# A change to a kernel

A Trainium2 kernel in raw Bass. Each change is traced through the code before it is run; then its result is given, and at the end why.

## The inputs

From the reference program:

~~~python
kernel_name = 'mk_flamingo_gated_d4_seqx_r4_e1ae16'
~~~

The reference program's inputs, by name, type and shape:

~~~text
x: float32 [8, 256, 256]
ctx_1024: float32 [8, 77, 256]
mask_BxS2_bf1: bool [8, 77]
g_xattn: float32 [4]
g_ffn: float32 [4]
L0_xattn_fm_w: float32 [16, 16]
L0_xattn_fm_b: float32 [16]
L0_xattn_fc_w: float32 [256, 512]
L0_xattn_fc_b: float32 [256]
L0_ffn_weight: float32 [256, 256]
L1_xattn_Wq: float32 [256, 256]
L1_xattn_bq: float32 [256]
L1_xattn_Wk: float32 [256, 256]
L1_xattn_bk: float32 [256]
L1_xattn_Wv: float32 [256, 256]
L1_xattn_bv: float32 [256]
L1_ffn_W1: float32 [1024, 256]
L1_ffn_b1: float32 [1024]
L1_ffn_W2: float32 [256, 1024]
L1_ffn_b2: float32 [256]
L2_xattn_wq_w: float32 [256, 256]
L2_xattn_wq_b: float32 [256]
L2_xattn_wk_w: float32 [256, 256]
L2_xattn_wk_b: float32 [256]
L2_xattn_wv_w: float32 [256, 256]
L2_xattn_wv_b: float32 [256]
L2_xattn_wo_w: float32 [256, 256]
L2_xattn_wo_b: float32 [256]
L2_ffn_router_w: float32 [8, 256]
L2_ffn_w1: float32 [8, 256, 1024]
L2_ffn_w2: float32 [8, 1024, 256]
L3_xattn_W1: float32 [256, 256]
L3_xattn_b1: float32 [256]
L3_xattn_W2: float32 [256, 256]
L3_xattn_b2: float32 [256]
L3_xattn_gamma: float32 [256]
L3_xattn_beta: float32 [256]
L3_ffn_weights: float32 [256, 256]
L3_ffn_scale: float32 [256]
L3_ffn_bias: float32 [256]
~~~

## The kernel

This version passes the check below. Parts that the changes do not touch are left out, as marked.

~~~python
B, S, D = 8, 256, 256
P = 128
CH = D // P
TT = B * S // P
TB = S // P
KEYS = 77
NK = B * KEYS
HALF = NK // 2
HEADS = 16
HG = 4
GR = HEADS // HG
GK = HG * KEYS
FF = 4 * D
E = 8
# ... lines 15 to 19 left out
WIDE = 28
MIXED_AT = (5, 9, 13, 17, 21, 25)
MIXED = len(MIXED_AT)
MT = WIDE + MIXED
# ... lines 24 to 31 left out
def build(nc, a, out, phases=8):
# ... lines 33 to 39 left out
    AX = mybir.AxisListType
    ctx = ExitStack()
    with ctx:
# ... lines 43 to 54 left out
            def past(self, n):
                return n + (self.base + 1)
# ... lines 57 to 62 left out
        class Chain:
            def __init__(self, eng, s, base=0):
                self.eng, self.s, self.base, self.n = eng, s, base, 0
            def step(self, ins):
                self.n += 1
                ins.then_inc(self.s.sem, 1)
            def settle(self):
                self.eng.wait_ge(self.s.sem, self.s.past(self.base + self.n))
            def link(self, ins):
                self.step(ins)
                self.settle()
# ... lines 74 to 144 left out
        xn = [sb(f"xn{i}", [P, TB, D]) for i in range(2)]
        xnT = [sb(f"xnT{i}", [P, CH, S]) for i in range(2)]
        wk = [sb(f"wk{i}", [P, 4, S]) for i in range(2)]
        ptall = sb("ptall", [P, 2 * HG * S + 304])
        pt = [ptall[0:KEYS, i * HG * S:(i + 1) * HG * S] for i in range(2)]
# ... lines 150 to 188 left out
        rwT = sb("rwT", [P, CH, E])
        lg = [sb(f"lg{i}", [P, TB, E]) for i in range(2)]
# ... lines 191 to 194 left out
        iota = sb("iota", [P, P + 4 * TT + MT])
        rown = sb("rown", [P, MT], i32)
        dest = sb("dest", [P, MT + MIXED], i32)
        gate2 = sb("gate2", [P, TT, 2])
        eid = sb("eid", [P, OWNERS], i32)
        xsb = [xn[0][:, 0, :], xn[0][:, 1, :], xn[1][:, 0, :]]
        xTb = [v.rearrange("p (c s) -> p c s", c=CH) for v in (xnT[0][:, 0, :], xnT[0][:, 1, :], xnT[1][:, 0, :])]
        tilew = ptall[:, 0:CH * FF].rearrange("p (v c n) -> p v c n", v=2, c=CH)
        hidT = [w[:, :, :].rearrange("p c s -> p (c s)") for w in wk]
# ... lines 204 to 206 left out
        xeT = post[2].rearrange("p (c s) -> p c s", c=CH)
# ... lines 208 to 228 stand in the diff
        acc_d = nc.dram_tensor("token_sum", [B * S + P, D], f32).ap()
# ... lines 230 to 232 left out
        def column(j):
            return MIXED_AT.index(j) if j in MIXED_AT else MIXED + j - sum(m < j for m in MIXED_AT)
        def owner(j, unit=0):
            return WIDE + UNITS * MIXED_AT.index(j) + unit if j in MIXED_AT else column(j) - MIXED
        def scattered(j):
            return 16 * sum(2 if i in MIXED_AT else 1 for i in range(j % 3, j + 1, 3))
        def landed(j):
            return 16 * (min(j // 3 + 1, (MT + 2 - j % 3) // 3) + j // 3)
# ... lines 241 to 292 left out
        rt_v = counted("rt_v")
        rt_a = counted("rt_a")
        rt_p = counted("rt_p")
        routed = counted("routed")
        inv_h = sem("inv_h")
        inv_q = sem("inv_q")
        s_kd = sem("s_kd")
        inv_v = counted("inv_v")
        inv_p = counted("inv_p")
        inv_s = counted("inv_s")
# ... lines 303 to 336 left out
        inv_d = sem("inv_d")
# ... lines 338 to 341 left out
        rt_t = counted("rt_t")
        rt_n = counted("rt_n")
        inv_b = counted("inv_b")
# ... lines 345 to 351 stand in the diff
            return E * EW + n * EW
# ... lines 353 to 360 left out
        xT5 = [wk[0][:, CH * h:CH * h + CH, :].rearrange("p c s -> p (c s)").rearrange("p (t c s) -> p t c s", t=TB, c=CH)
               for h in (1, 0, 0, 0)]
        def l5_cols(b):
            return bank(3)[:, 320 + TB * E * b:320 + TB * E * (b + 1)] if b < B // 2 else bank(3)[:, 0:TB * E]
        def top_kb(q, p):
            return kb[p] if q else kb_first[p]
        def top_wk(q, p, c):
            return wk[p][:, CH * (q % 2) + c, :] if q else wq[p][:, c, :]
# ... lines 369 to 378 left out
        def _(sp):
# ... lines 380 to 382 left out
            for dst, key in ((lower, "lower"), (iota, "iota"), (hsel, "hsel"), (cols, "cols")):
# ... lines 384 to 406 left out
            if phases >= 6:
# ... lines 408 to 415 left out
                for e in range(E):
# ... lines 417 to 434 left out
                for e in range(5, E):
# ... lines 436 to 440 left out
                sp.wait_ge(rt_v.sem, rt_v.past(GATED))
# ... lines 442 to 447 left out
                for u in range(3):
                    sp.wait_ge(s_st[(MT - 3 + u) % 3], scattered(MT - 3 + u))
# ... lines 450 to 463 left out
        def _(gp):
# ... lines 465 to 504 left out
            def lx_normal(b, j):
                i = GR * b + j
                gp.wait_ge(s_rd[0].sem, s_rd[0].past(i + 1))
                nc.gpsimd.tensor_tensor(flat(soft[j]), flat(soft[j]), rden[i % 2][:, :].unsqueeze(2)
                                        .broadcast_to([P, 8, KEYS]), ALU.mult).then_inc(sm_s.sem, 1)
# ... lines 510 to 546 left out
            if phases >= 4:
# ... lines 548 to 592 left out
                def top_shift(i):
# ... lines 594 to 596 left out
                    nc.gpsimd.tensor_tensor(dv, dv, mx[u][:, :].unsqueeze(2).broadcast_to([P, TB * HG, KEYS]),
                                            ALU.subtract).then_inc(sc_d.sem, 1)
                    if i + 2 < N4:
                        top_pads(u)
                def top_keys(q, p, c):
# ... lines 602 to 607 left out
                    src = k2[:, c, at:at + KEYS].unsqueeze(1).broadcast_to([P, 8, KEYS])
                    sel = hsel[:, 4:12].unsqueeze(2).broadcast_to([P, 8, KEYS])
                    nc.gpsimd.tensor_tensor(d2, src, sel, ALU.mult).then_inc(kb_s[4].sem, 1)
                def top_bias(q, p):
                    gp.wait_ge(nrm[4].sem, nrm[4].past(2 * q + p + 1))
                    two = x[:, 4 * q + 2 * p:4 * q + 2 * p + 2, :]
                    nc.gpsimd.tensor_tensor(two, two, gb[:, 1:2, :].broadcast_to([P, TB, D]), ALU.add
                                            ).then_inc(xb_s[4].sem, 1)
                def top_norm(i):
# ... lines 617 to 621 left out
                    nc.gpsimd.tensor_tensor(pv, pv, rden[u][:, :].unsqueeze(2).broadcast_to([P, TB * HG, KEYS]),
# ... lines 623 to 669 left out
                        l5_scale(B // 2)
            if phases >= 5:
# ... lines 672 to 677 stand in the diff
                for j in range(MT + 6):
                    if j < MT:
                        at = column(j)
                        gp.wait_ge(m_xp.sem, m_xp.past(max(j - 2, 0)))
                        gp.indirect_dma_start(xsb[j % 3], None, xs_d,
# ... lines 683 to 696 stand in the diff
                        gp.wait_ge(m_ys.sem, m_ys.past(i + 1))
                        if i:
                            gp.wait_ge(s_st[(i - 1) % 3], scattered(i - 1))
                        if i in MIXED_AT:
                            gp.indirect_dma_start(acc_d, bass.IndirectOffsetOnAxis(ap=dest[:, at:at + 1], axis=0),
                                                  ysb[u], None, compute_op=ALU.add).then_inc(s_st[u], 16)
                            gp.wait_ge(s_st[u], scattered(i) - 16)
                            gp.indirect_dma_start(acc_d, bass.IndirectOffsetOnAxis(ap=dest[:, MT + at:MT + at + 1], axis=0),
                                                  ysb[u], None, compute_op=ALU.add).then_inc(s_st[u], 16)
                        else:
                            gp.indirect_dma_start(acc_d, bass.IndirectOffsetOnAxis(ap=dest[:, at:at + 1], axis=0),
                                                  ysb[u], None, compute_op=ALU.add).then_inc(s_st[u], 16)
            def post_beta(b):
                two = x[:, TB * b:TB * b + TB, :]
                gp.wait_ge(n7, B + b + 1)
                nc.gpsimd.tensor_tensor(two, two, betg.unsqueeze(1).broadcast_to([P, TB, D]), ALU.add).then_inc(bet7, 1)
            def post_scaled(b):
# ... lines 714 to 717 left out
                nc.gpsimd.tensor_tensor(xb[p], xa[p], bc3[:, 0:1, :].broadcast_to([P, TB, D]), ALU.mult).then_inc(xb7, 1)
# ... lines 719 to 733 left out
        def _(ac):
            for s in seeds:
                ac.sem_inc(s, 1)
            ac.sem_inc(s_seeded, 1)
            def copy(dst, src):
                return nc.scalar.activation(dst, src, ACT.Copy)
# ... lines 740 to 750 left out
            def post_norm(dst, src, scale, shift):
                for t in range(TB):
                    ins = nc.scalar.activation(dst[:, t, :], src[:, t, :], ACT.Identity, bias=shift[:, t:t + 1],
                                               scale=scale[:, t, :])
# ... lines 755 to 767 left out
            def lx_features(b, r):
# ... lines 769 to 772 left out
                nc.scalar.activation(wk[p][:, :, :].rearrange("p (u r) s -> p u r s", r=2)[:, :, r, :],
                                     bank(2 + r).rearrange("p (u s) -> p u s", u=2), ACT.Exp, bias=cols[:, 0:1]
                                     ).then_inc(q_s[0].sem, 1)
            def lx_exp(b, j):
                ac.wait_ge(sc_r[0].sem, sc_r[0].past(GR * b + j + 1))
                nc.scalar.activation(soft[j][:, :, :], soft[j][:, :, :], ACT.Exp, scale=1.0 / 16).then_inc(ex_s[0].sem, 1)
# ... lines 779 to 833 left out
            def mid_norm_f(b):
# ... lines 835 to 838 left out
                post_norm(xn[p], rows2(b), rs_l[p], nm_l[p]).then_inc(fn, 1)
            def mid_turned_f(b):
# ... lines 841 to 844 left out
                copy(xnT[p][:, :, :].rearrange("p c s -> p (c s)"), bank(0)).then_inc(fk, 1)
# ... lines 846 to 866 left out
            def mid_exp(b):
                p = b % 2
                ac.wait_ge(ab, b + 1)
                nc.scalar.activation(pa[p], pa[p], ACT.Exp, scale=1.0 / 16).then_inc(ae, 1)
# ... lines 871 to 913 left out
            if phases >= 4:
# ... lines 915 to 931 left out
                def l5_turned(b):
# ... lines 933 to 935 left out
                    copy(xnT[b % 2][:, :, :].rearrange("p c s -> p (c s)"), bank(2 + 5 * (b % 2))).then_inc(xts[5].sem, 1)
# ... lines 937 to 945 left out
                def top_total(q, n):
                    p, row, total, mean, square = moments(q, n)
                    ac.wait_ge(done[3].sem, done[3].past(TT))
                    nc.scalar.activation(junk, row, ACT.Copy, accum_out=total).then_inc(gge, 1)
# ... lines 950 to 953 left out
                def top_turned(q, sides=range(2)):
                    for p in sides:
# ... lines 956 to 960 left out
                        copy(xnT[p][:, :, :].rearrange("p c s -> p (c s)"), bank((4 if q else 2) + p)).then_inc(xts[4].sem, 1)
                def top_queries(q, p):
# ... lines 963 to 969 left out
                    for m in range(CH):
                        src = bank((4 if q else 2) + p)[:, m * S:(m + 1) * S]
                        nc.scalar.activation(top_wk(q, p, m), src, ACT.Identity,
                                             bias=cols[:, 12 + m:13 + m], scale=-0.25).then_inc(q_s[4].sem, 1)
                def top_scores(i):
# ... lines 975 to 980 left out
                    nc.scalar.activation(topv8[u][:, :, 0:KEYS].rearrange("p (t h) k -> p t h k", t=TB),
                                         score_banks(i)[:, :, 0:GK].rearrange("p t (h k) -> p t h k", h=HG),
                                         ACT.Copy).then_inc(sc_r[4].sem, 1)
# ... lines 984 to 1005 left out
                def top_turned_probs(i):
# ... lines 1007 to 1009 left out
                    nc.scalar.activation(pt[i % 2][:, :].rearrange("p (u n) -> p u n", u=2), ps[2][0:KEYS, :, :],
                                         ACT.Copy).then_inc(pt_s[4].sem, 1)
# ... lines 1012 to 1104 left out
            if phases >= 5:
                for b in range(B // 2 + 1, B):
                    l5_turned(b - 1)
                    l5_norm(b)
                l5_turned(B - 1)
# ... lines 1110 to 1122 stand in the diff
                    ac.wait_ge(m_h.sem, m_h.past(j + 1))
                    if j >= 2:
# ... lines 1125 to 1127 left out
                def result(j):
# ... lines 1129 to 1133 left out
                    nc.scalar.activation(ysb[j % 3], bank(4)[:, 0:D], ACT.Copy, scale=gslot[:, at:at + 1]
                                         ).then_inc(m_ys.sem, 1)
                for j in range(MT + 1):
                    if j < MT:
# ... lines 1138 to 1141 left out
            def post_relu(b):
# ... lines 1143 to 1148 left out
                for m in range(CH):
                    ins = nc.scalar.activation(wk[p][:, m, :], bank(4)[:, m * S:(m + 1) * S], ACT.Relu,
# ... lines 1151 to 1170 left out
            def post_turned7(b):
# ... lines 1172 to 1175 left out
                nc.scalar.activation(xnT[p][:, :, :].rearrange("p c s -> p (c s)"), bank(0), ACT.Copy, scale=1.0 / 16
# ... lines 1177 to 1228 left out
        def _(ve):
# ... lines 1230 to 1393 left out
            def mid_most(b):
                p = b % 2
                ve.wait_ge(gn, b + 1)
                nc.vector.tensor_reduce(sm[:, :, 0, b], xng[p], AX.X, ALU.max, apply_absolute_value=True).then_inc(gm, 1)
# ... lines 1398 to 1444 left out
            if phases >= 4:
# ... lines 1446 to 1458 left out
                def drop_least(i):
# ... lines 1460 to 1464 left out
                    nc.vector.tensor_reduce(mx[u][:, :], topv8[u][:, :, 0:KEYS], AX.X, ALU.min)
# ... lines 1466 to 1526 left out
                def l5_pick(b):
# ... lines 1528 to 1530 left out
                    if b:
# ... lines 1532 to 1553 stand in the diff
                for k in range(B + 11):
                    if 1 <= k < B:
# ... lines 1556 to 1606 left out
                    top_last(p)
                    l5_stats(B - 2 + p)
# ... lines 1609 to 1633 stand in the diff
                                                ALU.mult, ALU.add))
                c5.link(nc.vector.tensor_scalar(raw, raw, MAGIC, None, ALU.add))
                c5.link(nc.vector.tensor_scalar(til[:, :, 4:12], raw2, MAGIC, None, ALU.subtract))
# ... lines 1637 to 1639 left out
                c5.link(nc.vector.tensor_scalar(wide, ends[:, 0, :], float(WIDE), None, ALU.min))
                c5.step(nc.vector.tensor_scalar(edge, wide, float(P), float(P * MIXED), ALU.mult, ALU.add))
                c5.link(nc.vector.scalar_tensor_tensor(narrow, wide, -float(UNITS), ends[:, 1, :], ALU.mult, ALU.add))
                c5.step(nc.vector.tensor_scalar(off[:, 0:8], edge[:, 3:11], -1.0, None, ALU.add))
# ... lines 1644 to 1651 stand in the diff
                past_wide, by_expert = (v.rearrange("p (q e) -> p q e", e=E) for v in (hit, cumo))
                c5.link(nc.vector.tensor_tensor(past_wide, by_expert, edge[:, 4:12].unsqueeze(1)
                                                .broadcast_to([P, 2 * TT, E]), ALU.is_ge))
                c5.link(nc.vector.tensor_tensor(past_wide, past_wide, jump.unsqueeze(1)
                                                .broadcast_to([P, 2 * TT, E]), ALU.mult))
                c5.link(nc.vector.tensor_tensor(cumo, cumo, hit, ALU.add))
                c5.link(nc.vector.tensor_tensor(hit, cumo, oh, ALU.mult))
                c5.link(nc.vector.tensor_reduce(where, hit.rearrange("p (q e) -> p q e", e=E), AX.X, ALU.add))
                c5.link(nc.vector.tensor_scalar(rr, where, 1.0 / P, -(P - 1) / (2.0 * P), ALU.mult, ALU.add))
# ... lines 1661 to 1693 stand in the diff
                    c5.step(nc.vector.tensor_tensor(past[:, at:at + n, :],
                                                    iota[:, 0:n].unsqueeze(2).broadcast_to([P, n, E - 1]),
                                                    stop[:, 4:11].unsqueeze(1).broadcast_to([P, n, E - 1]), ALU.is_ge))
                c5.settle()
                c5.link(nc.vector.tensor_reduce(ef, past, AX.X, ALU.add))
                c5.link(nc.vector.tensor_copy(eid[:, :], ef))
                ve.sem_inc(routed.sem, 1)
                def tile_weights(j, v):
# ... lines 1702 to 1705 left out
                    e = ve.value_load(eid[0:1, at:at + 1], min_val=0, max_val=E - 1)
# ... lines 1707 to 1710 left out
                def unit_copy(dst, j, g, at):
                    e = ve.value_load(eid[0:1, owner(j, g):owner(j, g) + 1], min_val=0, max_val=E - 1)
# ... lines 1713 to 1725 left out
                def unit_second(j):
                    unit_copy(unit_w2, j, 1, E * EW).then_inc(m_w2.sem, 1)
                def units_second(j):
                    ve.wait_ge(m_h.sem, m_h.past(j + 1))
                    for g in range(2, UNITS):
                        ins = unit_copy(unit_w[g - 2], j, g, E * EW)
# ... lines 1732 to 1734 left out
                    nc.vector.tensor_copy(hidT[j % 2].rearrange("p (v n) -> p v n", v=2), ps[3][:, :, :]
                                          ).then_inc(m_tc.sem, 1)
# ... lines 1737 to 1759 stand in the diff
                    c5.step(nc.vector.tensor_copy(gate2[:, :, 1], cum2))
                    c5.link(nc.vector.tensor_scalar(rr, pos, float(CAP), gates[:, 6:7], ALU.is_le, ALU.mult))
                    c5.step(nc.vector.tensor_tensor(gsent.rearrange("p (k t) -> p t k", k=2), gate2[:, :, :],
                                                    rr.rearrange("p (t k) -> p t k", k=2), ALU.mult))
                    assert c5.n == GATED
                for j in range(MT):
# ... lines 1766 to 1776 left out
                    nc.vector.tensor_copy(xTb[j % 3], bank(5)[:, 0:D].rearrange("p (c s) -> p c s", c=CH)
# ... lines 1778 to 1783 stand in the diff
            for dst, k in ((gamg, 0), (betg, 1)):
                nc.vector.tensor_scalar(dst, bc3[:, k, :], gates[:, 3:4], None, ALU.mult).then_inc(g7, 1)
            nc.vector.tensor_scalar(w3f, w3f, 0.0, 2.0, ALU.is_ge, ALU.mult).then_inc(w8p, 1)
# ... lines 1787 to 1789 left out
            nc.vector.tensor_tensor(w3f, w3f, bc3[:, 2:3, :].broadcast_to([P, CH, D]), ALU.mult).then_inc(w8p, 1)
# ... lines 1791 to 1793 left out
            def row_parts(dst, row, done, n):
# ... lines 1795 to 1798 left out
                nc.vector.tensor_tensor(row, row, hi, ALU.subtract).then_inc(p16, 1)
# ... lines 1800 to 1803 left out
                nc.vector.tensor_tensor(row, row, mid, ALU.subtract).then_inc(p16, 1)
# ... lines 1805 to 1820 left out
            def post_soft(b):
# ... lines 1822 to 1826 left out
                nc.vector.tensor_reduce(mx[p][:, 0:TB], sv, AX.X, ALU.max, negate=True).then_inc(sb7, 1)
# ... lines 1828 to 1857 left out
            def post_gated(b):
# ... lines 1859 to 1861 left out
                n = own_v.mark(nc.vector.tensor_tensor(ya[p], ya[p], gamg.unsqueeze(1).broadcast_to([P, TB, D]),
# ... lines 1863 to 1938 left out
        def _(pe):
            pe.wait_ge(s_seeded, 1)
            hot = ones[:, :].bitcast(bf16)
            def warm(n, b):
                for _ in range(n):
                    nc.tensor.matmul(bank(b)[:, 0:2 * P], hot[:, 0:P], hot, start=True, stop=True)
# ... lines 1945 to 2135 left out
            def mid_flip_f(b, k):
# ... lines 2137 to 2142 left out
                flip(bank(0), xn[b % 2]).then_inc(ft, 1)
# ... lines 2144 to 2245 left out
            if phases >= 4:
# ... lines 2247 to 2257 left out
                def top_queries(q, p):
                    pe.wait_ge(xts[4].sem, xts[4].past(2 * q + p + 1))
                    for m in range(CH):
                        for c in range(CH):
                            ins = nc.tensor.matmul(bank((4 if q else 2) + p)[:, m * S:(m + 1) * S], w2q[:, c, m * P:(m + 1) * P],
                                                   xnT[p][:, c, :], start=c == 0, stop=c == CH - 1)
# ... lines 2264 to 2272 left out
                def l5_logits_half(b):
# ... lines 2274 to 2276 left out
                    for t in range(TB):
                        for c in range(CH):
                            ins = nc.tensor.matmul(l5_cols(b)[:, t * E:(t + 1) * E], xT5[b][:, t, c, :], rwT[:, c, :],
                                                   start=c == 0, stop=c == CH - 1)
                    ins.then_inc(lg_p.sem, 1)
                def top_scores(i):
# ... lines 2283 to 2300 left out
                    for t in range(TB):
# ... lines 2302 to 2304 left out
                        ins = nc.tensor.matmul(dst.rearrange("p (h k) -> p h k", h=HG), identb[:, :],
                                               mrow[:, at:at + KEYS].unsqueeze(1).broadcast_to([P, HG, KEYS]),
                                               start=False, stop=True)
                    ins.then_inc(sc_p[4].sem, 1)
                def top_probs(i):
                    q, j = (i + 1) // ITEMS + 1, (i + 1) % ITEMS
                    pe.wait_ge(pt_s[4].sem, pt_s[4].past(i))
                    if N4 - 9 <= i < N4 - 1:
                        warm(14, 4)
# ... lines 2314 to 2342 left out
                def l5_logits(b):
# ... lines 2344 to 2346 left out
                    for t in range(TB):
                        for c in range(CH):
                            ins = nc.tensor.matmul(bank(3)[:, t * E:(t + 1) * E], xnT[b % 2][:, c, t * P:(t + 1) * P],
                                                   rwT[:, c, :], start=c == 0, stop=c == CH - 1)
# ... lines 2351 to 2363 stand in the diff
                    pe.wait_ge(sc_r[4].sem, sc_r[4].past(min(k + 2, N4)))
# ... lines 2365 to 2427 left out
                for k in range(N4 + 4):
# ... lines 2429 to 2441 left out
                    if 2 <= k < N4 + 2:
# ... lines 2443 to 2447 left out
                        if k == N4:
                            warm(8, 2)
# ... lines 2450 to 2461 left out
            if phases >= 5:
# ... lines 2463 to 2466 left out
                        l5_count(c)
# ... lines 2468 to 2488 stand in the diff
                pe.wait_ge(routed.sem, routed.past(1))
                warm(20, 3)
                pe.wait_ge(s_we, 2 * E * 16)
                def rows_t(j):
                    pe.wait_ge(s_ld[j % 3], landed(j))
                    pe.wait_ge(m_xs.sem, m_xs.past(j))
                    for c in range(CH):
                        ins = nc.tensor.transpose(bank(5)[:, c * P:(c + 1) * P], xsb[j % 3][:, c * P:(c + 1) * P],
                                                  ident[:, :])
                    ins.then_inc(m_xp.sem, 1)
                def first(j):
                    pe.wait_ge(m_xs.sem, m_xs.past(j + 1))
# ... lines 2501 to 2506 stand in the diff
                                ins = nc.tensor.matmul(ps[j % 2][:, v, k * P:(k + 1) * P],
# ... lines 2508 to 2511 left out
                def second(j):
                    pe.wait_ge(m_g.sem, m_g.past(j + 1))
                    pe.wait_ge(m_ys.sem, m_ys.past(j))
                    e = pe.value_load(eid[0:1, owner(j):owner(j) + 1], min_val=0, max_val=E - 1)
                    for k in range(FF // P):
                        ins = nc.tensor.matmul(bank(4)[:, 0:D], hidT[j % 2][:, k * P:(k + 1) * P],
                                               experts[:, bass.ds(e * EW + (E * EW + k * D), D)], start=k == 0,
                                               stop=k == FF // P - 1)
                    ins.then_inc(m_y.sem, 1)
                def first_mixed(j):
# ... lines 2522 to 2524 left out
                    e = pe.value_load(eid[0:1, owner(j):owner(j) + 1], min_val=0, max_val=E - 1)
# ... lines 2526 to 2546 left out
                def second_mixed(j):
# ... lines 2548 to 2551 left out
                    e = pe.value_load(eid[0:1, owner(j):owner(j) + 1], min_val=0, max_val=E - 1)
                    for k in range(FF // P):
                        for g in range(UNITS):
                            own = slice(UNIT * g, UNIT * g + UNIT)
                            w = (experts[:, bass.ds(e * EW + (E * EW + k * D), D)] if g == 0
                                 else (unit_w2 if g == 1 else unit_w[g - 2])[:, k * D:(k + 1) * D])
                            ins = nc.tensor.matmul(bank(4)[own, 0:D], hidT[j % 2][:, k * P + UNIT * g:k * P + UNIT * g + UNIT],
# ... lines 2559 to 2565 stand in the diff
                    if j < MT:
                        (first_mixed if j in MIXED_AT else first)(j)
# ... lines 2568 to 2577 left out
            def post_second(b):
# ... lines 2579 to 2584 left out
                for t in range(TB):
                    dst = bank(5)[:, t * D:(t + 1) * D]
                    for c in range(CH):
                        nc.tensor.matmul(dst, wk[p][:, c, t * P:(t + 1) * P], w3b[:, c, :], start=c == 0, stop=False)
# ... lines 2589 to 2617 left out
            def post_scores(b):
# ... lines 2619 to 2621 left out
                for t in range(TB):
                    for m in range(CH):
                        ins = nc.tensor.matmul(bank(1)[:, t * KEYS:(t + 1) * KEYS], xnT[b % 2][:, m, t * P:(t + 1) * P],
# ... lines 2625 to 2658 left out
            warm(100, 7)
            for k in range(B + 5):
# ... lines 2661 to 2666 left out
                if k < 3:
                    warm(6, 7)
# ... lines 2669 to 2672 left out
                if k >= B + 3:
                    warm(4, 0)
# ... lines 2675 to 2678 left out
                if k < 3:
                    warm(10, 7)
                if k < B:
                    post_flipp(k)
                if k >= B + 2:
                    warm(6 if k < B + 4 else 0, 0)
                if 0 <= k - 4 < B:
                    post_flip8(k - 4)
def kernel(**inputs):
    import numpy as np
# ... lines 2689 to 2691 left out
    i = {k: np.asarray(v) for k, v in inputs.items()}
    p = np.arange(128)
    fm = i["L0_xattn_fm_w"].T
    fmw = np.zeros((128, 2, 4, 2, 16), fm.dtype)
# ... lines 2696 to 2699 left out
    cols = np.zeros((128, 20), np.float32)
    cols[:, 0] = np.tile(i["L0_xattn_fm_b"], 8)
    cols[:, 15] = np.where(p // 16 % 2 == 0, 1.0, -1.0)
# ... lines 2703 to 2705 left out
    hsel = np.zeros((128, 14), np.float32)
    hsel[p, p // 32] = 1.0
# ... lines 2708 to 2715 stand in the diff
        "ctx": i["ctx_1024"][:, ::-1],
        "mask": i["mask_BxS2_bf1"][:, ::-1].reshape(-1).view(np.uint8),
        "g": np.concatenate([i["g_xattn"], i["g_ffn"]]),
        "ident": np.eye(128, dtype=np.float32),
        "lower": np.triu(np.ones((128, 128), np.float32)),
        "iota": iota, "hsel": hsel, "cols": cols,
        "rows": np.stack([i["L1_xattn_bv"], i["L2_xattn_wv_b"]]),
        "b2": np.stack([i["L3_xattn_b2"]]),
        "outb": np.stack([i["L0_xattn_fc_b"], i["L2_xattn_wo_b"]]),
# ... lines 2725 to 2732 left out
        "bc3": np.stack([i["L3_xattn_gamma"], i["L3_xattn_beta"], i["L3_ffn_scale"], i["L3_ffn_bias"]]),
# ... lines 2734 to 2737 left out
    for key, v in given.items():
        v = np.ascontiguousarray(v)
        arrays["in_" + key] = v
        aps[key] = nc.dram_tensor("in_" + key, v.shape, mybir.dt.from_np(v.dtype), kind="ExternalInput").ap()
    res = nc.dram_tensor("out_0", (B, S, D), mybir.dt.float32, kind="ExternalOutput").ap()
# ... lines 2743 to 2746 left out
~~~

## The check

Each version is built for the chip and then run in the instruction-level simulator with its race detector on. The run must end, and the outputs must be finite and agree with the reference within bounds. A version can fail by a data race, a semaphore race, a deadlock, NaN or inf, wrong values, a read of memory that it has not written, or a refusal by the build. The simulator fills memory that was never written with NaN and refuses most reads of bytes that still belong to an earlier tile.

## Change 1, to the kernel above

~~~diff
--- before.py
+++ after.py
@@ -208,21 +208,22 @@
         ye = post[3].rearrange("p (t d) -> p t d", t=TB)
         unit_w2 = xkeep[:, 0:8, :].rearrange("p t d -> p (t d)")
         unit_w = [x[:, 8 * k:8 * k + 8, :].rearrange("p t d -> p (t d)") for k in range(UNITS - 2)]
-        onehot = [w[:, 0:2, :].rearrange("p c s -> p (c s)").bitcast(bf16).rearrange("p (v n) -> p v n", n=P) for w in wk]
+        onehot = [w.rearrange("p v n -> p (v n)").bitcast(bf16).rearrange("p (v n) -> p v n", n=P) for w in
+                  (wk[0][:, 0:2, :], wk[1][:, 0:2, :], xnT[0])]
         onehot3 = wk[0][:, 2:4, :].rearrange("p c s -> p (c s)").bitcast(bf16).rearrange("p (v n) -> p v n", n=P)
         spots = ptall[:, 0:2 * TT * MT].bitcast(bf16).rearrange("p (q i j) -> p q i j", i=2, j=MT)
         here = ptall[:, 2 * TT * MT:3 * TT * MT].bitcast(bf16).rearrange("p (q j) -> p q j", j=MT)
         small = ptall[:, 2 * HG * S:2 * HG * S + 304]
         gidx, gslot = small[:, 0:MT].bitcast(i32), small[:, 48:48 + MT]
         gsent = small[:, 96:96 + 2 * TT]
-        sum0, sum1 = (v[:, :, :].rearrange("p t d -> p (t d)")[:, 0:384] for v in (xn[0], xnT[0]))
-        cum, cumo = xn[1][:, 1, :], xn[1][:, 0, :]
+        cumo, later = xn[1][:, 0, :], xn[1][:, 1, :]
         oh, hit = wk[1][:, 2, 0:P].bitcast(bf16), xnT[1][:, 0, :]
         marks = xn[0][:, :, :].rearrange("p t d -> p (t d)")[:, 384:512].bitcast(bf16)
         ones16, lower16 = marks[:, 0:P], marks[:, P:2 * P]
         ps = [ctx.enter_context(nc.psum_tensor(f"ps{i}", [P, 2, 512], f32)) for i in range(4)]
         def bank(i):
             return ps[i // 2][:, i % 2, :]
+        cum, cnt = bank(0)[:, 0:16 * TT], bank(0)[:, 16 * TT:16 * TT + 16]
         def score_banks(i):
             return ps[i % 2 if i else 2]
         xs_d = nc.dram_tensor("expert_in", [TT * P, D], f32).ap()
@@ -345,7 +346,8 @@
         block = ctx.enter_context(nc.Block())
         EMPTIED = (0, 2, 3, 6, 7, 4, 5, 1)
         TERN = 16
-        GATED = 52
+        LOCATED = 25
+        GATED = 38
         def rows2(b):
             return x[:, TB * b:TB * b + TB, :]
         def late(n):
@@ -672,6 +674,9 @@
                 for b in range(B // 2 + 1, B):
                     l5_scale(b)
             if phases >= 6:
+                gp.wait_ge(inv_h, 1)
+                nc.gpsimd.tensor_tensor(spots[:, :, 1, :], here, iota[:, P + 2 * TT:P + 4 * TT].unsqueeze(2)
+                                        .broadcast_to([P, 2 * TT, MT]), ALU.mult).then_inc(inv_q, 1)
                 gp.wait_ge(s_kd, KEPT)
                 gp.wait_ge(keep_s.sem, keep_s.past(B))
                 gp.wait_ge(inv_s.sem, inv_s.past(1))
@@ -683,14 +688,13 @@
                                               bass.IndirectOffsetOnAxis(ap=rown[:, at:at + 1], axis=0)
                                               ).then_inc(s_ld[j % 3], 16)
                     if j == 3:
+                        gp.wait_ge(inv_d, 1)
                         gp.wait_ge(s_kd, STORES)
                     if 0 <= j - 3 < MT:
                         at = column(j - 3)
                         gp.indirect_dma_start(gslot[:, at:at + 1], None, gate_d,
                                               bass.IndirectOffsetOnAxis(ap=gidx[:, at:at + 1], axis=0)
                                               ).then_inc(s_ld[j % 3], 16)
-                    if j == 6:
-                        gp.wait_ge(inv_d, 1)
                     if j >= 6:
                         i, u = j - 6, (j - 6) % 3
                         at = column(i)
@@ -1110,13 +1114,18 @@
                 ac.wait_ge(rt_v.sem, rt_v.past(1))
                 nc.scalar.activation(gate2[:, :, 1], gate2[:, :, 0], ACT.Exp).then_inc(rt_a.sem, 1)
             if phases >= 6:
-                ac.wait_ge(inv_h, 1)
-                nc.scalar.activation(spots[:, :, 0, :], here, ACT.Copy, scale=iota[:, P:P + 1]).then_inc(inv_b.sem, 1)
+                ac.wait_ge(rt_v.sem, rt_v.past(LOCATED))
                 for v in range(8):
                     ins = nc.scalar.activation(onehot3[:, v, :], iota[:, 0:P], ACT.Abs, scale=-1.0,
                                                bias=small[:, 96 + 32 + 24 + v:96 + 32 + 25 + v])
                 ins.then_inc(inv_b.sem, 1)
-                ac.wait_ge(inv_b.sem, inv_b.past(2))
+                ac.wait_ge(inv_h, 1)
+                for k in range(2):
+                    ins = nc.scalar.activation(spots.rearrange("p (t k) i j -> p t k i j", k=2)[:, :, k, 0, :],
+                                               here.rearrange("p (t k) j -> p t k j", k=2)[:, :, k, :], ACT.Copy,
+                                               scale=iota[:, P + k:P + k + 1])
+                ins.then_inc(inv_b.sem, 1)
+                ac.wait_ge(inv_b.sem, inv_b.past(1))
                 nc.scalar.activation(onehot3, onehot3, ACT.Relu, scale=-1.0, bias=ones[:, 0:1]).then_inc(inv_b.sem, 1)
                 ac.wait_ge(routed.sem, routed.past(1))
                 def gelu(j):
@@ -1532,22 +1541,13 @@
                         l5_keep(b - 1)
                         l5_mark(b - 1)
                     l5_choose(b)
-                lead = 8 * 16
                 oh3 = oh.rearrange("p (q e) -> p q e", e=E)
                 def l5_mark(b):
                     ve.wait_ge(rt_c.sem, rt_c.past(2 * b + 2))
                     nc.vector.tensor_tensor(oh3[:, 4 * b:4 * b + 4, :], iota[:, 0:E].unsqueeze(1).broadcast_to([P, 4, E]),
                                             topi[:, TB * b:TB * b + TB, :].rearrange("p t k -> p (t k)").unsqueeze(2)
                                             .broadcast_to([P, 4, E]), ALU.is_equal).then_inc(rt_o.sem, 1)
-                def l5_running(b):
-                    ve.wait_ge(rt_t.sem, rt_t.past(b + 1))
-                    for t in range(TB):
-                        at = lead + 16 * (TB * b + t)
-                        ve.wait_ge(rt_n.sem, rt_n.past(TB * b + t + 4))
-                        nc.vector.tensor_tensor(sum0[:, at:at + 16], bank(4 + b % 3)[:, 16 * t:16 * t + 16],
-                                                sum0[:, at - 16:at], ALU.add).then_inc(rt_n.sem, 1)
                 def l5_zeros():
-                    nc.vector.memset(sum0[:, lead - 16:lead], 0.0).then_inc(rt_n.sem, 1)
                     nc.vector.memset(small[:, 0:96], 0.0).then_inc(rt_n.sem, 1)
                     nc.vector.tensor_copy(ones16, ones[:, :]).then_inc(rt_n.sem, 1)
                     nc.vector.tensor_copy(lower16, lower[:, :]).then_inc(rt_n.sem, 1)
@@ -1609,25 +1609,19 @@
             if phases >= 5:
                 for b in range(B // 2, B):
                     l5_pick(b)
-                    if b > B // 2:
-                        for c in ((0, 1), (2, 3), ())[b - B // 2 - 1]:
-                            l5_running(c)
                 l5_keep(B - 1)
                 l5_mark(B - 1)
-                for b in range(B - 4, B - 1):
-                    l5_running(b)
                 c5 = Chain(ve, rt_v)
                 c5.link(nc.vector.tensor_tensor(gate2[:, :, 0], topv[:, :, 1], topv[:, :, 0], ALU.subtract))
-                l5_running(B - 1)
-                ve.wait_ge(rt_n.sem, rt_n.past(TT + 4))
+                ve.wait_ge(rt_n.sem, rt_n.past(3))
+                ve.wait_ge(rt_p.sem, rt_p.past(B))
                 til, til2, til3, ends = (small[:, 24 * k:24 * k + 24].rearrange("p (g n) -> p g n", g=2) for k in range(4))
                 off, raw, edge = small[:, 256:272], small[:, 272:288], small[:, 288:300]
                 where, tl, rr, pos = (small[:, 96 + 32 * k:128 + 32 * k] for k in range(4))
                 one = small[:, 224:240]
-                cnt = sum0[:, 23 * 16:24 * 16]
                 raw2 = raw.rearrange("p (g n) -> p g n", g=2)
                 wide, narrow, jump = til[:, 0, :], til[:, 1, :], til2[:, 0, 0:8]
-                c5.link(nc.vector.tensor_tensor(off[:, 0:8], cnt[:, 0:8], cnt[:, 8:16], ALU.add))
+                c5.link(nc.vector.tensor_reduce(off[:, 0:8], cnt.rearrange("p (k e) -> p e k", k=2), AX.X, ALU.add))
                 c5.step(nc.vector.tensor_scalar(raw[:, 0:8], off[:, 0:8], 1.0 / P, (UNIT - 1 - (P - 1) / 2.0) / P,
                                                 ALU.mult, ALU.add))
                 c5.link(nc.vector.tensor_scalar(raw[:, 8:16], off[:, 0:8], 1.0 / UNIT, (UNIT - 1) / (2.0 * UNIT),
@@ -1644,8 +1638,6 @@
                 c5.link(nc.vector.scalar_tensor_tensor(jump, narrow[:, 3:11], float(UNIT), edge[:, 4:12], ALU.mult,
                                                        ALU.subtract))
                 c5.link(nc.vector.tensor_tensor(off[:, 8:16], off[:, 0:8], cnt[:, 0:8], ALU.add))
-                ve.wait_ge(rt_p.sem, rt_p.past(B))
-                c5.link(nc.vector.tensor_tensor(cum, bank(0)[:, 0:256], sum0[:, lead - 16:23 * 16], ALU.add))
                 c5.link(nc.vector.tensor_tensor(cumo.rearrange("p (t n) -> p t n", t=TT),
                                                 cum.rearrange("p (t n) -> p t n", t=TT),
                                                 off.unsqueeze(1).broadcast_to([P, TT, 16]), ALU.add))
@@ -1661,33 +1653,23 @@
                 c5.link(nc.vector.tensor_scalar(tl, rr, MAGIC, None, ALU.add))
                 c5.link(nc.vector.tensor_scalar(rr, tl, MAGIC, None, ALU.subtract))
                 c5.step(nc.vector.scalar_tensor_tensor(tl, rr, -float(P), where, ALU.mult, ALU.add))
+                assert c5.n == LOCATED
                 nc.vector.tensor_tensor(here, iota[:, 0:MT].unsqueeze(1).broadcast_to([P, 2 * TT, MT]),
                                         rr.unsqueeze(2).broadcast_to([P, 2 * TT, MT]), ALU.is_equal).then_inc(inv_h, 1)
                 c5.settle()
-                ve.wait_ge(inv_h, 1)
-                nc.vector.tensor_tensor(spots[:, :, 1, :], here, iota[:, P + 2 * TT:P + 4 * TT].unsqueeze(2)
-                                        .broadcast_to([P, 2 * TT, MT]), ALU.mult).then_inc(inv_q, 1)
                 def places(k):
-                    if k >= 2:
-                        ve.wait_ge(inv_p.sem, inv_p.past(k - 1))
-                    nc.vector.tensor_tensor(onehot[k % 2],
+                    nc.vector.tensor_tensor(onehot[k],
                                             iota[:, 0:P].unsqueeze(1).broadcast_to([P, 8, P]),
                                             tl[:, 8 * k:8 * k + 8].unsqueeze(2).broadcast_to([P, 8, P]), ALU.is_equal
                                             ).then_inc(inv_v.sem, 1)
                 for k in range(3):
                     places(k)
-                c5.link(nc.vector.tensor_tensor(hit, cum, oh, ALU.mult))
-                c5.link(nc.vector.tensor_reduce(pos, hit.rearrange("p (q e) -> p q e", e=E), AX.X, ALU.add))
+                c5.step(nc.vector.tensor_tensor(hit, cum, oh, ALU.mult))
                 ve.wait_ge(inv_p.sem, inv_p.past(4))
-                vt, v1, v2, v3, v4 = (ptall[:, k * MT:(k + 1) * MT] for k in range(5))
-                c5.link(nc.vector.tensor_copy(vt, bank(2)[:, MT:2 * MT]))
-                c5.link(nc.vector.scalar_tensor_tensor(v1, vt, float(P), bank(2)[:, 0:MT], ALU.mult, ALU.add))
-                c5.step(nc.vector.tensor_scalar(v2, vt, 15.5, -2048.0, ALU.is_ge, ALU.mult))
-                c5.link(nc.vector.tensor_scalar(v3, vt, 31.5, -2048.0, ALU.is_ge, ALU.mult))
-                second_choice, apart = small[:, 256:256 + MIXED], small[:, 272:272 + MIXED]
-                c5.step(nc.vector.tensor_scalar(second_choice, vt[:, 0:MIXED], 31.5, None, ALU.is_ge))
-                c5.link(nc.vector.tensor_tensor(v4, v2, v1, ALU.add))
-                nc.vector.tensor_tensor(rown[:, :], v4, v3, ALU.add).then_inc(inv_s.sem, 1)
+                vr, v1, v2, v3, v4 = (later[:, k * MT:(k + 1) * MT] for k in range(5))
+                apart = small[:, 272:272 + MIXED]
+                c5.link(nc.vector.tensor_copy(v3, bank(2)[:, MT:2 * MT]))
+                nc.vector.tensor_tensor(rown[:, :], v3, bank(2)[:, 0:MT], ALU.add).then_inc(inv_s.sem, 1)
                 past = ptall[:, 5 * MT:5 * MT + (E - 1) * OWNERS].rearrange("p (n e) -> p n e", e=E - 1)
                 ef = here.rearrange("p q j -> p (q j)").bitcast(f32)[:, 0:OWNERS]
                 for at, n, stop in ((0, WIDE, wide), (WIDE, UNITS * MIXED, narrow)):
@@ -1737,23 +1719,29 @@
                 ve.wait_ge(routed.sem, routed.past(1))
                 ve.wait_ge(s_we, 2 * E * 16)
                 tile_weights(0, 1)
-                c5.link(nc.vector.tensor_scalar(v3, v1, 32.0, -16.0, ALU.mult, ALU.add))
-                c5.step(nc.vector.scalar_tensor_tensor(v4, vt, 1.0 - 32.0 * P, v3, ALU.mult, ALU.add))
-                c5.link(nc.vector.tensor_scalar(v2, v1, 2047.5, None, ALU.is_lt))
-                c5.step(nc.vector.tensor_scalar(gidx, v4, 0.0, None, ALU.max))
-                c5.link(nc.vector.tensor_tensor(v3, v2, iota[:, P + 4 * TT:P + 4 * TT + MT], ALU.mult))
-                nc.vector.tensor_tensor(dest[:, 0:MT], rown[:, :], v3, ALU.add).then_inc(inv_d, 1)
-                ve.wait_ge(inv_d, 1)
                 tile_weights(0, 0)
-                nowhere = iota[:, P + 4 * TT:P + 4 * TT + MIXED]
-                c5.link(nc.vector.tensor_tensor(apart, nowhere, dest[:, 0:MIXED], ALU.subtract))
-                c5.link(nc.vector.tensor_tensor(apart, apart, second_choice, ALU.mult))
-                c5.link(nc.vector.tensor_tensor(dest[:, MT:MT + MIXED], nowhere, apart, ALU.subtract))
-                nc.vector.tensor_tensor(dest[:, 0:MIXED], dest[:, 0:MIXED], apart, ALU.add).then_inc(inv_d, 1)
+                def destinations():
+                    c5.step(nc.vector.tensor_tensor(v1, v3, bank(2)[:, 0:MT], ALU.add))
+                    c5.link(nc.vector.tensor_copy(vr, rown[:, :]))
+                    c5.step(nc.vector.tensor_tensor(v1, v1, vr, ALU.subtract))
+                    c5.step(nc.vector.tensor_scalar(v2, v3, 32.0, None, ALU.is_lt))
+                    c5.link(nc.vector.tensor_scalar(v4, vr, 2.0 * TT, P * TT - 0.5, ALU.mult, ALU.add))
+                    c5.step(nc.vector.tensor_tensor(v2, v2, iota[:, P + 4 * TT:P + 4 * TT + MT], ALU.mult))
+                    c5.link(nc.vector.scalar_tensor_tensor(v4, v3, 1.0 / P - 2.0 * TT, v4, ALU.mult, ALU.add))
+                    c5.step(nc.vector.scalar_tensor_tensor(gidx, v1, 4.0 * TT, v4, ALU.mult, ALU.add))
+                    c5.link(nc.vector.tensor_tensor(dest[:, 0:MT], rown[:, :], v2, ALU.add))
+                    nowhere = iota[:, P + 4 * TT:P + 4 * TT + MIXED]
+                    c5.link(nc.vector.tensor_tensor(apart, nowhere, dest[:, 0:MIXED], ALU.subtract))
+                    c5.link(nc.vector.scalar_tensor_tensor(apart, v1[:, 0:MIXED], 4.0, apart, ALU.mult, ALU.mult))
+                    c5.step(nc.vector.tensor_tensor(dest[:, MT:MT + MIXED], nowhere, apart, ALU.subtract))
+                    c5.step(nc.vector.tensor_tensor(dest[:, 0:MIXED], dest[:, 0:MIXED], apart, ALU.add))
+                    c5.settle()
+                    ve.sem_inc(inv_d, 1)
             if phases >= 6:
                 def gate_slots():
                     cum2 = small[:, 240:256]
                     ve.wait_ge(rt_a.sem, rt_a.past(1))
+                    c5.step(nc.vector.tensor_reduce(pos, hit.rearrange("p (q e) -> p q e", e=E), AX.X, ALU.add))
                     c5.link(nc.vector.tensor_scalar(one, gate2[:, :, 1], 1.0, None, ALU.add))
                     c5.link(nc.vector.reciprocal(gate2[:, :, 0], one))
                     c5.link(nc.vector.tensor_tensor(cum2, gate2[:, :, 1], gate2[:, :, 0], ALU.mult))
@@ -1778,6 +1766,7 @@
                                           ).then_inc(m_xs.sem, 1)
                     if j == 0:
                         gate_slots()
+                        destinations()
                 for v in (1, 0):
                     tile_weights(MT - 1, v)
             ve.wait_ge(s_w[7], 5 * 16)
@@ -2351,13 +2340,18 @@
                     ins.then_inc(lg_p.sem, 1)
                 def l5_count(b):
                     pe.wait_ge(rt_o.sem, rt_o.past(b + 1))
-                    pe.wait_ge(rt_n.sem, rt_n.past(TB * max(b - 2, 0) + 4))
-                    if b < 4:
+                    if b == 0:
+                        pe.wait_ge(rt_n.sem, rt_n.past(3))
                         pe.wait_ge(done[4].sem, done[4].past(TT))
-                    nc.tensor.matmul(bank(4 + b % 3)[:, 0:32], ones16, oh[:, 32 * b:32 * b + 32],
-                                     start=True, stop=True).then_inc(rt_t.sem, 1)
-                    nc.tensor.matmul(bank(0)[:, 32 * b:32 * b + 32], lower16, oh[:, 32 * b:32 * b + 32],
-                                     start=True, stop=True).then_inc(rt_p.sem, 1)
+                    for t in range(TB * b, TB * b + TB):
+                        n = TT - t
+                        nc.tensor.matmul(bank(0)[:, 16 * t + 16:16 * TT + 16].rearrange("p (n e) -> p n e", n=n), ones16,
+                                         oh[:, 16 * t:16 * t + 16].unsqueeze(1).broadcast_to([P, n, 16]),
+                                         start=t == 0, stop=False)
+                    for t in range(TB * b, TB * b + TB):
+                        ins = nc.tensor.matmul(bank(0)[:, 16 * t:16 * t + 16], lower16, oh[:, 16 * t:16 * t + 16],
+                                               start=False, stop=t == TT - 1)
+                    ins.then_inc(rt_p.sem, 1)
                 def top_final(q, m, k):
                     p, t = m // 2, m % 2
                     pe.wait_ge(oc_s, ITEMS // 2 * q + p + 3)
@@ -2468,21 +2462,20 @@
                 l5_logits(B - 1)
                 for b in range(B - 3, B):
                     l5_count(b)
-                warm(60, 3)
-                for k in range(4):
-                    if k:
-                        warm(6, 3)
+                warm(70, 3)
+                for k in (0, 1, 3, 2):
                     if k == 0:
                         pe.wait_ge(inv_q, 1)
-                        pe.wait_ge(inv_b.sem, inv_b.past(1))
+                        pe.wait_ge(inv_b.sem, inv_b.past(2))
                     if k == 3:
+                        warm(6, 3)
                         pe.wait_ge(inv_b.sem, inv_b.past(3))
-                    if k < 3:
+                    else:
                         pe.wait_ge(inv_v.sem, inv_v.past(k + 1))
                     for v in range(8):
-                        ins = nc.tensor.matmul(bank(2)[:, 0:2 * MT], onehot3[:, v, :] if k == 3 else onehot[k % 2][:, v, :],
+                        ins = nc.tensor.matmul(bank(2)[:, 0:2 * MT], onehot3[:, v, :] if k == 3 else onehot[k][:, v, :],
                                                spots[:, 8 * k + v, :, :], start=k == 0 and v == 0,
-                                               stop=k == 3 and v == 7)
+                                               stop=k == 2 and v == 7)
                     ins.then_inc(inv_p.sem, 1)
             if phases >= 6:
                 warm(30, 3)
@@ -2501,6 +2494,8 @@
                     if j >= 2:
                         pe.wait_ge(m_g.sem, m_g.past(j - 1))
                     for v in (1, 0):
+                        if j == 0 and v == 0:
+                            rows_t(1)
                         pe.wait_ge(m_w.sem, m_w.past(2 * j + 2 - v))
                         for k in range(FF // P // 2):
                             for c in range(CH):
@@ -2559,7 +2554,6 @@
                                                    w, start=k == 0, stop=k == FF // P - 1)
                     ins.then_inc(m_y.sem, 1)
                 rows_t(0)
-                rows_t(1)
                 for j in range(MT + 1):
                     if 1 <= j < MT - 1:
                         rows_t(j + 1)
@@ -2708,8 +2702,8 @@
     hsel[p, 4 + p // 16] = 1.0
     hsel[p, 12 + p // 32 % 2] = 1.0
     iota = np.concatenate([np.tile(np.arange(128, dtype=np.float32), (128, 1)),
-                           (np.arange(32) // 2 * 128 + np.arange(128)[:, None]).astype(np.float32),
-                           np.tile((np.arange(32) // 2 + 16 * (np.arange(32) % 2 + 1)).astype(np.float32), (128, 1)),
+                           (np.arange(32) % 2 * 0.25 + np.arange(128)[:, None] - 64.0).astype(np.float32),
+                           np.tile((128 * (np.arange(32) // 2) + 64).astype(np.float32), (128, 1)),
                            np.tile((2048 + np.arange(128))[:, None], (1, MT)).astype(np.float32)], 1)
     given = {
         "x": i["x"],
~~~

### Trace

1. Hunks in order.
- Views: `onehot` gets a third buffer (`xnT[0]`). `sum0`/`sum1` go. `later` is `xn[1][:, 1, :]`. `cum` and `cnt` become bank 0 columns 0:256 and 256:272.
- Constants: `LOCATED = 25`, `GATED = 38`.
- Pool: multiplies `spots[..1..]` itself, and waits `inv_d` at j = 3 instead of 6.
- Scalar: `onehot3` first (after `LOCATED`), then two half copies into `spots[..0..]`.
- Vector: `l5_running` and its PSUM sums go. The row arithmetic is rewritten. `destinations()` moves into j = 0.
- Tensor: `l5_count` accumulates prefixes in bank 0. Slot matmuls run in order 0, 1, 3, 2. `rows_t(1)` moves inside `first(0)`.
- Host: new `iota` columns.

2. Do the bank 0 columns add up? For t = 0 the ones matmul covers 16:272 with n = 16 and `start=True`; for t = 7, 128:272 with n = 9; for t = 15, 256:272 with n = 1. Widths equal 16n each time. Column block t gets ones from every earlier t plus `lower16` of its own, which is the old sum of bank 0 and `sum0`. Block 16 receives all sixteen totals. The start at t = 0 clears the bits of the whole bank (the Trainium skill's PSUM page), so `lower16` on columns 0:16 overwrites and the rest add. Counts up to 2048 are exact.

3. Could another start in bank 0 clear bits between counts? After `done[4].past(TT)`, waited at b = 0, the printed layer 5 work uses banks 2 and 7 (`bank(2 + 5 * (b % 2))`) and bank 3. The old code already kept bank 0 data over the same span. Lines 2463 to 2466 are partly hidden. The final `stop` lands on t = 15, and last_mm has no hardware effect.

4. Removed waits. `rt_t` served only `l5_running`. `rt_n` now counts exactly three increments in `l5_zeros` and is waited as 3. `done[4]` at b = 0 covers later counts on the same queue. Vector waits `rt_p.past(B)` before reading `cnt`; one increment per b sits on the last matmul. Each new operation on bank 0 has at most one PSUM input: reduce of `cnt`, `cnt` with `off`, `cum` with `off`, `cum` with `oh`.

5. Chain counts. Gate difference 1, reduce 2, raw 3 and 4, magic 5, til 6, then hidden lines 1637 to 1639. After them: wide, edge, narrow, off (4), jump, off, cumo (3), six to `rr`, three to `tl`. That is 22 plus the hidden ones. The old 52 checks with three hidden links: 26 through `tl`, 12 through `eid`, 8 in the old destinations, 6 in gates. So `LOCATED` is 25. Then `hit` 26, `v3` 27, `past` 28 and 29, `ef` 30, `eid` 31, `pos` 32, six more to 38. Both assertions hold.

6. Is `onehot[2]` on `xnT[0]` free? Its 512 fp32 give 8 by 128 bf16. The last readers are layer 5 logits, which precede `rt_p`. `xTb[0]` and `xTb[1]` overwrite it at Vector j = 0 and 1, after `inv_p` 4. `hit` is `xnT[1][:, 0, :]`, shared with `xTb[2]`, written only at j = 2 after `pos` is reduced. Whether an `sb` object offers `.rearrange` without indexing is not printed; this remains a small build risk.

7. Spots writers. Pool and Scalar both wait `inv_h`, whose producer runs after Vector has seen `rt_p` B, so old readers of `ptall` are finished. Pool's operands are SBUF. PE at k = 0 waits `inv_q` 1 and `inv_b` 2 (abs = 1, spots = 2), at k = 3 `inv_b` 3. Relu waits `inv_b` 1. Scalar's read of `tl[24:32]` follows rt_v 25. `ef` over `here` follows `inv_p` 4, hence both readers.

8. Are bf16 values exact? p − 64 + 0.25k spans −64 to 63.25, at most 255 quarters: 8 significant bits. 128t + 64 is 64(2t + 1), at most 31 times 64. Both are exact. Order k = 0, 1, 3, 2 starts at k = 0 and stops at k = 2; the slices 8k + v still match `tl`.

9. Row algebra. `rown` = 128t + p + 0.25k as int drops the quarter under truncation or nearest rounding. Empty slots give 0. `v1` becomes 0.25k. `v4` = 32r + 2047.5, then + (128t + 64)(1/128 − 32) gives 32p + t. `gidx` adds 16k, as before. An empty slot gives 2047.5, so index 2047 or 2048, inside the 4096 sent gates and finite; its destination is 2048 + p. For k = 1 in a mixed tile `apart` = nowhere − dest, so the second list holds dest and the first nowhere; k = 0 is the reverse; an empty one goes nowhere.

10. Hazards inside `destinations`. `v1` sum is settled by the `vr` link; `v1` difference and `v2` by the `v4` link; `v2` product by the second `v4` link. The last two steps only read the linked `apart`. `c5.settle()` precedes `ve.sem_inc(inv_d, 1)`, which covers `gidx` too. The `rown` read comes after many later settled links on the same FIFO.

11. Memory life. `tile_weights(0, 0)` now runs before `destinations` and fills the v = 0 half of `tilew`, `ptall[:, 0:1024]`. The temporaries moved to `later` (5 × 34 = 170 of 256); `small` begins at 2048. `later` is not in `xsb`. If a hidden `ysb` overlapped it, `result(0)` still needs the gate gather, issued after `inv_d`.

12. Bank 2 is read late: does `first(1)` write `ps[1]`, banks 2 and 3, meanwhile? It waits `m_xs.past(2)`, posted by Vector at j = 1 after `destinations` settled. `first(0)` uses `ps[0]`; `cum` there was last read by `hit`, settled before `routed`. `warm(30, 3)` stays in bank 3.

13. Deadlock? Pool issues gathers 0 to 3, gather 3 needing only `m_xp` 1, then waits `inv_d`. Vector j = 0 needs gather 0, `m_xp` 1 and `rt_a`. `rows_t(1)` needs `s_ld[1]` at 16 and `m_xs` 1, both obtainable. SP's gate store needs rt_v 38, posted before `destinations`. No cycle appears. Middle trip j = 1 calls `rows_t(2)`; the last, j = MT − 2, calls `rows_t(MT - 1)`: all tiles are covered once.

14. Weighing: no printed line yields a fault. The riskiest new access is Vector's late read of `bank(2)` against `first(1)`, closed by `pe.wait_ge(m_xs.sem, m_xs.past(j + 1))`. The residue is hidden bank 0 use and `xnT[0].rearrange`. The forecast is a pass.

Verdict before the run: it passes the check (chance of passing: 84 in 100).

### Result

The version passed the check.

## Why change 1 passed

A near version failed with a data race:

~~~text
RaceCondition: Single-core race (core 0)
READ(ptall) without proper synchronization with prior op WRITE(ptall) which is DVE instruction #1677, but this READ is only synchronized with DVE instructions through #1669.
Prior Instruction I-6697 : DVE TensorScalarPtr wait:S[rt_v]>=46 out=[dt.int32@ptall_set+2048:[[2352, 128], [1, 34]]] in=[dt.float32@xn1_set+290:[[512, 128], [1, 34]], 64, dt.float32@xn1_set+392:[[512, 128], [1, 34]]] op0=AluOpType.mult reverse0=False op1=AluOpType.add reverse1=False apply_transpose=False is_tensor_scalar_addr=False is_scalar_tensor_tensor=True is_tensor_tensor_scan=False negate_second_output=False  update:S[rt_v]++1
[cut]
~~~

From that version to this one:

~~~diff
--- before.py
+++ after.py
@@ -689,4 +689,5 @@
                                               ).then_inc(s_ld[j % 3], 16)
                     if j == 3:
+                        gp.wait_ge(inv_d, 1)
                         gp.wait_ge(s_kd, STORES)
                     if 0 <= j - 3 < MT:
@@ -695,6 +696,4 @@
                                               bass.IndirectOffsetOnAxis(ap=gidx[:, at:at + 1], axis=0)
                                               ).then_inc(s_ld[j % 3], 16)
-                    if j == 6:
-                        gp.wait_ge(inv_d, 1)
                     if j >= 6:
                         i, u = j - 6, (j - 6) % 3
~~~

The place most easily broken is Pool's read of `gidx`. Before the change `gidx` was written among the `c5` links before the gate work, so the sync engine's `rt_v.past(GATED)` at 52 covered it. Pool's `gp.wait_ge(s_kd, STORES)` likely passed that on through the gate store, whose lines are left out. Now `gsent` is `c5` step 38, equal to `GATED`, and `destinations()` writes `gidx` afterwards as its eighth instruction, so `s_kd` says nothing about it. The new `gp.wait_ge(inv_d, 1)` at `j == 3` stands before the first gate gather, and `inv_d` rises only after `c5.settle()`.

The near version waited for `inv_d` at `j == 6`, after the gathers of trips 3 to 5 and that of trip 6. Its message names the write to ptall+2048 as DVE #1677, waiting for `rt_v` 46 (38, plus the 7 counted instructions before it in `destinations()`, plus 1 from `past`). The read was ordered through #1669 only. The gap of eight fits `gsent` at #1669 and `gidx` at #1677. The printed part of the message does not name the reader. The two versions differ only in where Pool waits for `inv_d`, and the only printed reads of `gidx` are Pool's gate gathers, so the reader is one of those gathers. The deciding rule comes from the code and the message: a wait covers only writes made before the increment it awaits.

The trace in hindsight. The forecast was right. Step 10 decided it: `inv_d` follows `c5.settle()` and covers `gidx`; steps 11 and 13 put Pool's wait before the gate gathers. No step said that `s_kd` had stopped covering `gidx`, and step 14 ranked the late `bank(2)` read higher.

False: step 8, "at most 255 quarters": −64 is 256 quarters, still exact in bf16 as a power of two. Step 10, "only read the linked `apart`": both also read other operands, `nowhere` in one and `dest[:, 0:MIXED]` in the other, the latter linked earlier.

Step 3 leaned on unseen bank 0 use, step 5 on three unseen links, step 6 on `xnT[0].rearrange`, step 7 on old `ptall` readers, step 11 on `ysb`. The pass settles the build and simulator side of these; the chip was not run.

To carry over. When a write moves past the increment that published it, here `gidx` past `GATED`, list its readers on other engines and check that each waits, before its first read, for an increment that follows the completion of the new write, as `inv_d` does after `c5.settle()`.
